# A change to a kernel

A Trainium2 kernel in Tile. Each change is traced through the code before it is run; then its result is given, and at the end why.

## The inputs

The reference program's inputs, by name, type and shape:

~~~text
x: float32 [4, 512, 512]
ctx_2048: float32 [4, 64, 512]
itok_Sx4_0_63: int32 [512, 4]
g_xattn: float32 [2]
g_ffn: float32 [2]
L0_xattn_desc_router: float32 [64, 512]
L0_xattn_W_q: float32 [512, 512]
L0_xattn_b_q: float32 [512]
L0_ffn_gate_w: float32 [32, 512]
L0_ffn_bias: float32 [32]
L0_ffn_w_gate: float32 [32, 256, 512]
L0_ffn_w_up: float32 [32, 256, 512]
L0_ffn_w_down: float32 [32, 512, 256]
L0_ffn_sg: float32 [256, 512]
L0_ffn_su: float32 [256, 512]
L0_ffn_sd: float32 [512, 256]
L1_ffn_router_w: float32 [8, 512]
L1_ffn_gate_w: float32 [8, 512, 352]
L1_ffn_up_w: float32 [8, 512, 352]
L1_ffn_down_w: float32 [8, 352, 512]
L1_ffn_s_gate_w: float32 [512, 704]
L1_ffn_s_gate_b: float32 [704]
L1_ffn_s_up_w: float32 [512, 704]
L1_ffn_s_up_b: float32 [704]
L1_ffn_s_down_w: float32 [704, 512]
L1_ffn_s_down_b: float32 [512]
~~~

## The kernel

This version passes the check below. Parts that the changes do not touch are left out, as marked.

~~~python
import math
from contextlib import ExitStack
import concourse.bass as bass
import concourse.tile as tile
from concourse import mybir
from concourse._compat import with_exitstack
from concourse.masks import make_identity
F32 = mybir.dt.float32
I32 = mybir.dt.int32
AF = mybir.ActivationFunctionType
ALU = mybir.AluOpType
AX = mybir.AxisListType
PSUM = bass.MemoryType.PSUM
DRAM = bass.MemoryType.DRAM
P = 128
B, S, D = 4, 512, 512
T = B * S
NT = T // P
TB = S // P
DC = D // P
N = 64
KSET = 4
HEADS = 16
HD = D // HEADS
# ... lines 25 to 27 left out
HC = CAP - P
NT2 = 3 * E0 // 2
NSLOT = E0 * CAP
# ... lines 31 to 33 left out
NROW = 9
NYK = 6
NW = 3
WROW = 2 * DC * I1
GROUPS = [[TB * b + g for b in range(B)] for g in range(TB)]
EARLY = 2
PLACE = {t: (g, j) for g, ts in enumerate(GROUPS) for j, t in enumerate(ts)}
EPS = 1e-5
BIG = 3.0e38
SENT = -3.3e38
HIT = 3.3e38
EXP = [1.000000032258689, 0.4999999419164143, 0.16666430800008777, 0.041668004726484326,
       0.008374195651311374, 0.0013843606757282282]
ATANH = [2.0000000079251326, 0.6666631453227477, 0.4002491838338203, 0.2796046659571802,
         0.28179035143824765]
@with_exitstack
def flamingo_gated(
# ... lines 51 to 54 left out
    gate0T, bias0, wgu0, wd0, wsgu0, wsd0,
    gate1T, wgu1, wd1, wsg1, wsu1, wsd1, sgb1, sub1, sdb1,
    out,
):
    nc = tc.nc
    V, A, G, PE = nc.vector, nc.scalar, nc.gpsimd, nc.tensor
    const = ctx.enter_context(tc.tile_pool(name="const", bufs=1))
    dram = ctx.enter_context(tc.tile_pool(name="dram", bufs=1, space=DRAM))
    sm = ctx.enter_context(tc.tile_pool(name="sm", bufs=2))
    work = ctx.enter_context(tc.tile_pool(name="work", bufs=2))
    ps_t = ctx.enter_context(tc.tile_pool(name="ps_t", bufs=2, space=PSUM))
    ps = ctx.enter_context(tc.tile_pool(name="ps", bufs=2, space=PSUM))
    h_dram = dram.tile([T, D + E0], F32, name="h_dram")
    y_dram = dram.tile([NSLOT + P, D], F32, name="y_dram")
    cnt_dram = dram.tile([(NT + 1) * E0, P], F32, name="cnt_dram")
    h4_dram = dram.tile([T, D], F32, name="h4_dram")
    slot_dram = dram.tile([E1 * T, 2], F32, name="slot_dram")
    y4_dram = dram.tile([2 * T, D], F32, name="y4_dram")
    xs = [const.tile([P, D], F32, name=f"x{t}") for t in range(NT)]
    lnT = [const.tile([P, DC, S], F32, name=f"lnT{g}") for g in range(B)]
    descT_sb = const.tile([P, DC, N], F32, name="descT_sb")
    nc.sync.dma_start(out=descT_sb, in_=descT)
    wq_sb = []
    for ec in range(DC):
        wq = work.tile([P, D], F32, name=f"wq{ec}", tag="row", bufs=NROW)
        nc.sync.dma_start(out=wq, in_=w_q[ec * P : (ec + 1) * P, :])
        wq_sb.append(wq)
    itok_sb = const.tile([P, TB, KSET], I32, name="itok_sb")
    nc.sync.dma_start(out=itok_sb, in_=itok.rearrange("(s p) k -> p s k", p=P))
    bq_sb = const.tile([P, DC], F32, name="bq_sb")
    nc.sync.dma_start(out=bq_sb, in_=b_q)
    gx = const.tile([P, 2], F32, name="gx")
    nc.sync.dma_start(out=gx, in_=g_xattn.partition_broadcast(P))
    gf = const.tile([P, 2], F32, name="gf")
    nc.sync.dma_start(out=gf, in_=g_ffn.partition_broadcast(P))
    ctx_sb = const.tile([P, B // 2, D], F32, name="ctx_sb")
    gate0_sb = const.tile([P, DC, E0], F32, name="gate0_sb")
    bias0_sb = const.tile([P, E0], F32, name="bias0_sb")
    gate1_sb = const.tile([P, DC, E1], F32, name="gate1_sb")
# ... lines 94 to 107 left out
    ident = const.tile([P, P], F32, name="ident")
    make_identity(nc, ident)
    ones = const.tile([P, P], F32, name="ones")
    V.memset(ones, 1.0)
    tri = const.tile([P, P], F32, name="tri")
# ... lines 113 to 116 left out
    inv_n = const.tile([P, P], F32, name="inv_n")
    V.memset(inv_n, 1.0 / N)
    tokid = const.tile([P, NT], I32, name="tokid")
    G.iota(tokid, pattern=[[P, NT]], base=0, channel_multiplier=1)
    tok1 = const.tile([P, NT], F32, name="tok1")
    G.tensor_scalar(tok1, tokid, 1.0, None, ALU.add)
    scope12 = ExitStack()
    sm12 = scope12.enter_context(tc.tile_pool(name="sm12", bufs=1))
    tri1 = sm12.tile([P, P], F32, name="tri1")
    G.tensor_tensor(tri1, tri, ident, ALU.add)
    ident2 = sm12.tile([P, N], F32, name="ident2")
    G.tensor_tensor(ident2, ident[:, :N], ident[:, N:], ALU.add)
    iota_i = sm12.tile([P, N], I32, name="iota_i")
    G.iota(iota_i, pattern=[[1, N]], base=0, channel_multiplier=0)
    iota_f = sm12.tile([P, N], F32, name="iota_f")
    G.tensor_copy(iota_f, iota_i)
    NQ = NT2 // 3
    slot_no = const.tile([P, NQ, 3], F32, name="slot_no")
    for r in range(3):
        G.tensor_scalar(
            slot_no[:, :, r], tok1[:, 0:1].to_broadcast([P, NQ]), -1.0 + (P if r == 1 else 0), None, ALU.add
        )
    G.tensor_scalar(slot_no[HC:, :, 1], slot_no[HC:, :, 1], -float(HC), None, ALU.add)
    odd = const.tile([P, NQ, 3], F32, name="odd")
# ... lines 141 to 143 left out
    expert_i = sm12.tile([P, NQ, 3], I32, name="expert_i")
    G.iota(expert_i, pattern=[[2, NQ], [0, 3]], base=0, channel_multiplier=0)
    expert = const.tile([P, NQ, 3], F32, name="expert")
    G.tensor_copy(expert, expert_i)
    G.tensor_tensor(expert, expert, odd, ALU.add)
    neg4e = const.tile([P, NQ, 3], F32, name="neg4e")
    G.tensor_scalar(neg4e, expert, -float(P // E0), None, ALU.mult)
    zrow_i = sm12.tile([P, NQ, 2], I32, name="zrow_i")
    G.iota(zrow_i, pattern=[[-3 * P, NQ], [-2 * P, 2]], base=NSLOT, channel_multiplier=1)
    zrow = sm12.tile([P, NQ, 2], F32, name="zrow")
    G.tensor_copy(zrow, zrow_i)
    back = sm12.tile([P, NQ, 2], F32, name="back")
    G.memset(back, 0.0)
    G.memset(back[:, :, 1], float(CAP))
    wbuf = [const.tile([P, WROW + 3 * D], F32, name=f"wbuf{w}") for w in range(NW)]
    def rsqrt_near(y, w, a):
        q = w[1]
        V.tensor_scalar(y.bitcast(I32), a.bitcast(I32), -0.5, 1597463007.0, ALU.mult, ALU.add)
        V.tensor_tensor(w[0], y, y, ALU.mult)
        V.tensor_tensor(w[0], w[0], a, ALU.mult)
        V.tensor_scalar(q, w[0], 0.375, -1.25, ALU.mult, ALU.add)
        V.tensor_tensor(q, q, w[0], ALU.mult)
        V.scalar_tensor_tensor(y, q, 1.875, y, ALU.add, ALU.mult)
    def rsqrt(a, n, tag):
        y = sm.tile([P, n], F32, name=f"rs_{tag}", tag=f"rs_{n}")
        w = sm.tile([P, 2, n], F32, name=f"rw_{tag}", tag=f"rw_{n}")
        rsqrt_near(y, (w[:, 0], w[:, 1]), a)
        w = w[:, 0]
        V.tensor_tensor(w, y, y, ALU.mult)
        V.scalar_tensor_tensor(w, w, -0.5, a, ALU.mult, ALU.mult)
        V.scalar_tensor_tensor(y, w, 1.5, y, ALU.add, ALU.mult)
        return y
    def exp_parts(e, c, m, q):
        magic = 12582912.0
        V.tensor_scalar(c, c, -87.0, None, ALU.max)
        V.tensor_scalar(m, c, 1.4426950408889634, magic, ALU.mult, ALU.add)
        V.tensor_scalar(m, m, magic, None, ALU.subtract)
        V.scalar_tensor_tensor(c, m, -0.693359375, c, ALU.mult, ALU.add)
        V.scalar_tensor_tensor(c, m, 2.12194440e-4, c, ALU.mult, ALU.add)
        V.tensor_scalar(q, c, EXP[-1], None, ALU.mult)
        for a in EXP[-2::-1]:
            V.scalar_tensor_tensor(q, q, a, c, ALU.add, ALU.mult)
        V.tensor_scalar(c.bitcast(I32), m, 127.0, 8388608.0, ALU.add, ALU.mult)
        V.scalar_tensor_tensor(e, q, 1.0, c, ALU.add, ALU.mult)
    def exp_neg(e, a, n, tag):
        m = sm.tile([P, n], F32, name=f"em_{tag}", tag=f"em_{tag}")
        q = sm.tile([P, n], F32, name=f"eq_{tag}", tag=f"eq_{tag}")
        exp_parts(e, a, m, q)
    def normalize(dst, t, mv, rstd, j):
        V.tensor_scalar(dst, xs[t], mv[:, j, 0:1], rstd[:, j : j + 1], ALU.subtract, ALU.mult)
    def transposed(dst, src, name, part=slice(0, P)):
        pt = ps_t.tile([P, DC, P], F32, name=name, tag="pt")
        for c in range(DC):
            PE.transpose(pt[:, c, :], src[:, c * P : (c + 1) * P], ident)
        A.copy(dst, pt[:, :, part])
    def top_picks(s, k, width, v8, rep, mr):
        n = s.shape[1]
        for j in range(n):
            V.max(out=v8[:, j, :], in_=s[:, j, :width])
        V.tensor_copy(rep[:, :, :k], v8[:, :, :k])
        for j in range(n):
            V.match_replace(
                out=mr[:, j, :], in_to_replace=rep[:, j, :], in_values=s[:, j, :], imm_value=HIT
            )
    before = ExitStack()
    ENG = mybir.EngineType
    before.enter_context(tc.manual_schedule(engines={ENG.PE, ENG.DVE, ENG.Activation}))
    inv_sqrt_d = 1.0 / math.sqrt(D)
    NP = 2 * TB
    def tiles2(p):
        return [GROUPS[2 * p + a][k] for k in range(B) for a in range(2)]
    zero = work.tile([P, D], F32, name="zero", tag="row", bufs=NROW)
    G.memset(zero, 0.0)
    full = sm12.tile([E0, P], F32, name="full")
# ... lines 218 to 221 left out
    chain = sm12.tile([P, 7, NP * E0], F32, name="chain")
    flat = chain.rearrange("p a n -> p (a n)")
    itok_f = sm12.tile([P, TB, KSET], F32, name="itok_f")
    V.tensor_copy(itok_f, itok_sb)
    mask, bm = chain[:, 0, :].rearrange("p (g n) -> p g n", n=N), sm12.tile([P, TB, N], F32, name="bm")
    for g in range(TB):
        V.tensor_scalar(mask[:, g, :], iota_f, itok_f[:, g, 0:1], None, ALU.is_equal)
        for k in range(1, KSET):
            V.scalar_tensor_tensor(
                mask[:, g, :], iota_f, itok_f[:, g, k : k + 1], mask[:, g, :], ALU.is_equal, ALU.max
            )
    V.tensor_scalar(bm, mask, 1.0, BIG, ALU.subtract, ALU.mult)
    pm = ps.tile([P, D], F32, name="pm", tag="g")
    for ec in range(2):
# ... lines 236 to 240 left out
    pb = ps.tile([1, N], F32, name="pb", tag="u")
# ... lines 242 to 245 left out
    msum = sm12.tile([P, 1], F32, name="msum")
    mrow = work.tile([P, D], F32, name="mrow", tag="sg")
# ... lines 248 to 250 left out
    bq_desc = sm12.tile([1, N], F32, name="bq_desc")
    V.tensor_copy(bq_desc, pb)
    pmt = ps.tile([P, DC + 1, N], F32, name="pmt", tag="u")
# ... lines 254 to 256 left out
    mT = sm12.tile([P, DC, N], F32, name="mT")
# ... lines 258 to 262 left out
    s1 = sm12.tile([P, NP, N + 6], F32, name="s1")
    G.memset(s1[:, :, N:], SENT)
    v1, rep1 = [sm12.tile([P, NP, 8], F32, name=n) for n in ("v1", "rep1")]
    G.memset(rep1, SENT)
    PARTS = [[0], [1], [2, 3]]
    stats1, scores1, wa1, gates1 = {}, {}, {}, {}
    def tiles1(u):
        return [t for g in PARTS[u] for t in GROUPS[g]]
    def look1(u):
        n = len(tiles1(u))
        s6 = sm12.tile([P, n, 6], F32, name=f"s61_{u}", tag="s61")
        mv = stats1[u] = sm12.tile([P, n, 2], F32, name=f"mv1_{u}", tag=f"mv1_{u}")
        for j, t in enumerate(tiles1(u)):
            V.bn_stats(s6[:, j, :], xs[t])
            V.bn_aggr(mv[:, j, :], s6[:, j, :])
    def score1(p):
        pss = ps.tile([P, S], F32, name=f"pss{p}", tag="g")
# ... lines 280 to 285 left out
        sT = work.tile([P, S], F32, name=f"sT{p}", tag="sg")
        A.copy(sT, pss)
        scores1[p] = ps_t.tile([P, B, 2 * N], F32, name=f"pst{p}", tag="pt")
        for k in range(B):
            PE.transpose(scores1[p][:, k, :], sT[:, k * P : (k + 1) * P], ident)
    def pick1(u):
        na = len(PARTS[u])
        n = B * na
        a = sm12.tile([P, 5, n], F32, name=f"a1_{u}", tag="a1", bufs=2)
# ... lines 295 to 309 left out
        top_picks(s, 2, N, v, rep1[:, :n], mr)
        V.tensor_tensor(d, v[:, :, 1], v[:, :, 0], ALU.subtract)
        exp_parts(r, d, m, q)
        V.tensor_scalar(d, r, 1.0, None, ALU.add)
        V.reciprocal(d, d)
        V.tensor_scalar(d, d, gx[:, 0:1], None, ALU.mult)
        wa = wa1[u] = sm12.tile([P, n, N], F32, name=f"wa{u}", tag=f"wa{n}")
# ... lines 317 to 320 left out
    norms2 = [sm12.tile([P, 5, NP], F32, name=f"n2_{p}") for p in range(2)]
    def mix1(u):
# ... lines 323 to 325 left out
        pw = ps_t.tile([P, na, 2, P], F32, name=f"pw{u}", tag="pt")
# ... lines 327 to 330 left out
        wT = work.tile([P, 2, 2, P], F32, name=f"wT{u}", tag="xnT", bufs=3)
        A.copy(wT[:, :na], pw)
        def sums(kk, a):
            for r in range(2):
                k = 2 * kk + r
                j, i = B * a + k, 2 * k + off + a
                t = tiles1(u)[j]
                po = ps.tile([P, D], F32, name=f"po1_{t}", tag="ou"[(kk * na + a) % 2])
                h = slice(r * N, (r + 1) * N)
                PE.matmul(po, lhsT=wT[h, a, kk, :], rhs=ctx_sb[h, kk, :], start=True, stop=True)
                V.scalar_tensor_tensor(
                    xs[t], po, gates1[u][:, j : j + 1], xs[t], ALU.mult, ALU.add, accum_out=a5[:, 4, i : i + 1]
                )
        def means(c):
            V.tensor_scalar(a5[:, 0, c], a5[:, 4, c], -1.0 / D, None, ALU.mult)
        def squares(i):
            t = tiles2(p)[i]
            sq = work.tile([P, S], F32, name=f"sq{t}", tag="sg")
            A.activation(sq, xs[t], AF.Square, bias=a5[:, 0, i : i + 1], accum_out=a5[:, 1, i : i + 1])
        for h in range(na):
            for kk, a in [(h, 0), (h, 1)] if na == 2 else [(0, 0), (1, 0)]:
                sums(kk, a)
            yield
            some = range(4 * h, 4 * h + 4) if na == 2 else range(off, NP, 2)
            means(slice(some[0], some[-1] + 1, some[1] - some[0]))
            for i in some:
                squares(i)
            yield
    def cols(t):
        g, j = PLACE[t]
        return lnT[g][:, :, j * P : (j + 1) * P]
    def norm2(p):
        nm, ss, va, nb, _ = [norms2[p][:, j, :] for j in range(5)]
        V.tensor_scalar(va, ss, 1.0 / D, EPS, ALU.mult, ALU.add)
        rs = rsqrt(va, NP, f"b{p}")
        V.tensor_tensor(nb, nm, rs, ALU.mult)
        norms2[p] = rs, nb
    def turn2(p):
        rs, nb = norms2[p]
        for j, t in enumerate(tiles2(p)):
            h = work.tile([P, D], F32, name=f"h{t}", tag="row", bufs=NROW)
            V.tensor_scalar(h, xs[t], rs[:, j : j + 1], nb[:, j : j + 1], ALU.mult, ALU.add)
            nc.sync.dma_start(out=h_dram[t * P : (t + 1) * P, :D], in_=h)
            transposed(cols(t), h, f"pth{t}")
    lgs = {}
    def logits2(p):
        pl = ps.tile([P, S], F32, name=f"pl{p}", tag="u")
# ... lines 378 to 383 left out
        lT = work.tile([P, S], F32, name=f"lT{p}", tag="sg")
        A.copy(lT[: 2 * E0, :], pl[: 2 * E0, :])
        plt = ps_t.tile([P, B, 2 * E0], F32, name=f"plt{p}", tag="pt")
        for k in range(B):
            PE.transpose(plt[:, k, :], lT[: 2 * E0, k * P : (k + 1) * P], ident[: 2 * E0, : 2 * E0])
        lgs[p] = sm12.tile([P, NP * E0], F32, name=f"lg{p}", tag="lg", bufs=2)
        A.copy(lgs[p], plt.rearrange("p k e -> p (k e)"))
    s2 = sm12.tile([P, NP, E0 + 2], F32, name="s2")
    G.memset(s2[:, :, E0:], SENT)
    v2, rep2 = [sm12.tile([P, NP, 8], F32, name=n) for n in ("v2", "rep2")]
    G.memset(rep2, SENT)
    sel2 = sm12.tile([P, B, TB, E0], F32, name="sel2")
    rows2 = sm12.tile([P, B, TB, E0], F32, name="rows2")
    G.memset(rows2[:, :, 0, :], 0.0)
    def gate2(p):
# ... lines 399 to 426 left out
        if p == 0:
            V.tensor_copy(rows2[:, :, 1, :], sel2[:, :, 0, :])
            V.tensor_tensor(rows2[:, :, 2, :], sel2[:, :, 0, :], sel2[:, :, 1, :], ALU.add)
        else:
            V.tensor_tensor(rows2[:, :, 3, :], rows2[:, :, 2, :], sel2[:, :, 2, :], ALU.add)
        yield
        sc4 = sc.rearrange("p (k a) e -> p k a e", a=2)
        V.tensor_tensor(sc4, sc4, sel, ALU.mult)
        r = sm12.tile([P, NP], F32, name=f"r2_{p}", tag="r2")
# ... lines 436 to 438 left out
        wts = sm12.tile([P, B, 2, E0], F32, name=f"wts{p}", tag="wts")
# ... lines 440 to 445 left out
    def load_w0(w, wgu_d, wd_d):
        wgu = wbuf[w % NW][:, : 2 * DC * I0].rearrange("p (c i) -> p c i", c=DC)
        wd = wbuf[w % NW][:, 2 * DC * I0 :][:, : I0 // P * D].rearrange("p (c d) -> p c d", d=D)
        nc.sync.dma_start(out=wgu, in_=wgu_d)
        nc.sync.dma_start(out=wd, in_=wd_d)
        return wgu, wd
    lim = const.tile([P, 2], F32, name="lim")
# ... lines 453 to 456 left out
    def shared0(g, wgu, wd, early):
        it = work.tile([P, I0 // P, S], F32, name=f"it0s_{g}", tag="it")
        for ic in range(I0 // P):
            pg = ps.tile([P, S], F32, name=f"pg0s_{g}_{ic}", tag="g")
            pu = ps.tile([P, S], F32, name=f"pu0s_{g}_{ic}", tag="u")
# ... lines 462 to 467 left out
            sg = work.tile([P, 512], F32, name=f"sg0s_{g}_{ic}", tag="sg")
            A.activation(sg, pg, AF.Silu)
            if early:
                A.mul(it[:, ic, :], pu, gf[:, 0:1])
                G.tensor_tensor(it[:, ic, :], it[:, ic, :], sg, ALU.mult)
                G.tensor_scalar(it[:, ic, :], it[:, ic, :], lim[:, 0:1], lim[:, 1:2], ALU.min, ALU.max)
            else:
                V.scalar_tensor_tensor(it[:, ic, :], sg, gf[:, 0:1], pu, ALU.mult, ALU.mult)
                V.tensor_scalar(it[:, ic, :], it[:, ic, :], lim[:, 0:1], lim[:, 1:2], ALU.min, ALU.max)
            yield
        for j, t in enumerate(GROUPS[g]):
            po = ps.tile([P, D], F32, name=f"po0s_{t}", tag="o")
# ... lines 480 to 486 left out
            if early:
                A.copy(xs[t], po)
            else:
                V.tensor_tensor(xs[t], po, xs[t], ALU.add)
            if j % 2 == 1:
                yield
    def run(steps):
        for _ in steps:
            pass
# ... lines 496 to 501 left out
    next(mix[0])
    next(mix[0])
    score1(1)
    run(pick1(1))
    look1(2)
    next(mix[1])
    next(mix[1])
    pick = pick1(2)
    next(pick)
    norm2(0)
    turn2(0)
    run(pick)
    logits2(0)
    for _ in range(2):
        next(mix[2])
        next(mix[2])
    route0, route1 = gate2(0), gate2(1)
    early0, early1 = [shared0(g, *ws0, True) for g in range(EARLY)]
    next(early0)
    next(route0)
    norm2(1)
    next(early0)
    turn2(1)
    run(route0)
    logits2(1)
    run(early0)
    next(early1)
    next(early1)
    for _ in range(4):
        next(route1)
    upto = sm12.tile([P, B + 1, E0], F32, name="upto")
    G.memset(upto[:, 0, :], 0.0)
    row_sum = sm12.tile([P, B, E0], F32, name="row_sum")
    V.tensor_tensor(row_sum, rows2[:, :, 3, :], sel2[:, :, 3, :], ALU.add)
    for k in range(B):
        V.tensor_tensor(upto[:, k + 1, :], upto[:, k, :], row_sum[:, k, :], ALU.add)
    V.tensor_tensor(rows2, rows2, upto[:, :B, None, :].to_broadcast([P, B, TB, E0]), ALU.add)
    ptot = ps.tile([P, NT, E0], F32, name="ptot", tag="g")
    prior = rows2.rearrange("p k j e -> p (k j) e")
    PE.matmul(ptot[:, : NT - 1, :], lhsT=ones, rhs=prior[:, 1:, :], start=True, stop=True)
    PE.matmul(ptot[:, NT - 1, :], lhsT=ones, rhs=upto[:, B, :], start=True, stop=True)
    run(route1)
    pcnt = ps.tile([P, B, P], F32, name="pcnt", tag="u")
    for k in range(B):
        PE.matmul(pcnt[:, k, :], lhsT=sel2[:, k, :, :], rhs=tri1, start=True, stop=False)
        PE.matmul(pcnt[:, k, :], lhsT=rows2[:, k, :, :], rhs=ones, start=False, stop=True)
    counts = work.tile([P, B, P], F32, name="counts", tag="row", bufs=NROW)
    A.copy(counts, pcnt)
    nc.sync.dma_start(out=cnt_dram[: NT * E0, :].rearrange("(k p) t -> p k t", p=P), in_=counts)
    ppos = ps.tile([P, NT, E0], F32, name="ppos", tag="o")
    PE.matmul(ppos, lhsT=tri, rhs=sel2.rearrange("p k j e -> p (k j) e"), start=True, stop=False)
    PE.matmul(ppos, lhsT=ones, rhs=prior, start=False, stop=True)
    ended = flat[:, : NT * E0]
    in_tile = sm12.tile([P, 2, E0], F32, name="in_tile")
    for h in range(2):
        V.tensor_scalar(ended, ptot.rearrange("p t e -> p (t e)"), slot_no[:, 0, h : h + 1], None, ALU.is_le)
        V.tensor_reduce(in_tile[:, h, :], ended.rearrange("p (t e) -> p e t", e=E0), AX.X, ALU.add)
    lookf = sm12.tile([P, NQ, 3], F32, name="lookf")
    for r, h, s_, p_ in ((0, 0, 0, slice(0, P)), (2, 0, 1, slice(0, P)), (1, 1, 0, slice(0, HC)), (1, 1, 1, slice(HC, P))):
        V.scalar_tensor_tensor(
            lookf[p_, :, r], in_tile[p_, h, s_::2], float(E0), expert[p_, :, r], ALU.mult, ALU.add
        )
    look2 = const.tile([P, NT2], I32, name="look2")
    V.tensor_copy(look2, lookf.rearrange("p q r -> p (q r)"))
    tok2 = const.tile([P, NT2], F32, name="tok2")
    V.scalar_tensor_tensor(
        tok2, lookf.rearrange("p q r -> p (q r)"), float(P // E0), neg4e.rearrange("p q r -> p (q r)"),
        ALU.mult, ALU.add,
    )
    slots2 = slot_no.rearrange("p q r -> p (q r)")
    get2 = const.tile([P, NT2], I32, name="get2")
    rows_of = const.tile([P, NT, 8], I32, name="rows_of")
    key2, kept2 = [
        chain[:, j : j + 2, :].rearrange("p a n -> p (a n)").rearrange("p (t e) -> p t e", e=E0) for j in (2, 4)
    ]
    back_, zrow_ = [
        v.rearrange("p q s -> p (q s)")[:, None, :].to_broadcast([P, NT, E0]) for v in (back, zrow)
    ]
    V.scalar_tensor_tensor(key2, ppos, float(P), back_, ALU.is_ge, ALU.mult)
    V.tensor_tensor(key2, key2, ppos, ALU.subtract)
    V.scalar_tensor_tensor(
        kept2, ppos, float(CAP), sel2.rearrange("p k j e -> p (k j) e"), ALU.is_lt, ALU.mult
    )
    V.tensor_tensor(key2, key2, zrow_, ALU.add)
    V.tensor_tensor(key2, key2, kept2, ALU.mult)
    run(early1)
    before.close()
    by_hand = ExitStack()
    by_hand.enter_context(tc.manual_schedule(engines={ENG.PE, ENG.DVE}))
    loop = ExitStack()
    loop.enter_context(tc.manual_schedule(engines={ENG.Pool}))
    weights, rows0, xbTs, sgs, its = {}, {}, {}, {}, {}
    def parts0(i):
        q, r = divmod(i, 3)
        if r == 1:
            return [(slice(0, HC), 2 * q), (slice(HC, P), 2 * q + 1)]
        return [(slice(0, P), 2 * q + r // 2)]
    def weights0(i):
        for _, e in parts0(i):
            if e not in weights:
                weights[e] = load_w0(1 + e, wgu0[e], wd0[e])
    FIND = [range(0, 2), range(2, 4)] + [range(i, i + 4) for i in range(4, NT2, 4)]
    found = {}
    def find0(k):
        found[k] = work.tile([P, 4, P], F32, name=f"found{k}", tag="xn")
        for j, i in enumerate(FIND[k]):
            G.indirect_dma_start(
                out=found[k][:, j, :],
                out_offset=None,
                in_=cnt_dram[:, :],
                in_offset=bass.IndirectOffsetOnAxis(ap=look2[:, i : i + 1], axis=0),
                bounds_check=(NT + 1) * E0 - 1,
                oob_is_err=False,
            )
            yield
    def count0(k):
        c, n, f = slice(FIND[k][0], FIND[k][-1] + 1), len(FIND[k]), found.pop(k)
        V.tensor_tensor(f[:, :n], f[:, :n], slots2[:, c, None].to_broadcast([P, n, P]), ALU.is_le)
        tok = tok2[:, c]
        ct = sm.tile([P, 4], F32, name=f"ct{k}", tag="ct")
        V.tensor_reduce(ct[:, :n], f[:, :n], AX.X, ALU.add)
        V.tensor_tensor(tok, tok, ct[:, :n], ALU.add)
        V.tensor_scalar(get2[:, c], tok, float(T - 1), None, ALU.min)
    def get0(i):
        rows0[i] = work.tile([P, D + E0], F32, name=f"xb{i}", tag="row", bufs=NROW)
        G.indirect_dma_start(
            out=rows0[i],
            out_offset=None,
            in_=h_dram[:, :],
            in_offset=bass.IndirectOffsetOnAxis(ap=get2[:, i : i + 1], axis=0),
            bounds_check=T - 1,
            oob_is_err=False,
        )
    def in0(i):
        xbTs[i] = work.tile([P, DC, P], F32, name=f"xbT{i}", tag="xnT", bufs=3)
        transposed(xbTs[i], rows0[i], f"ptb{i}")
    def up0(i):
        xbT, xb = xbTs.pop(i), rows0.pop(i)
        gu = ps.tile([P, 2 * I0], F32, name=f"gu{i}", tag="g")
        for c in range(DC):
            for p_, e in parts0(i):
                PE.matmul(
                    gu[p_, :], lhsT=xbT[:, c, p_], rhs=weights[e][0][:, c, :],
                    start=(c == 0), stop=(c == DC - 1),
                )
        sg = work.tile([P, 512], F32, name=f"sgb{i}", tag="sg")
        A.activation(sg[:, :I0], gu[:, :I0], AF.Silu)
        for p_, e in parts0(i):
            V.scalar_tensor_tensor(
                sg[p_, :I0], gu[p_, I0:], xb[p_, D + e : D + e + 1], sg[p_, :I0], ALU.mult, ALU.mult
            )
        sgs[i] = sg
    def turn0(i):
        pt = ps.tile([P, I0 // P, P], F32, name=f"ptj{i}", tag="u")
        sg = sgs.pop(i)
        for ic in range(I0 // P):
            PE.transpose(pt[:, ic, :], sg[:, ic * P : (ic + 1) * P], ident)
        its[i] = work.tile([P, I0 // P, P], F32, name=f"itb{i}", tag="it")
        A.copy(its[i], pt)
    def down0(i):
        it = its.pop(i)
        po = ps.tile([P, D], F32, name=f"pob{i}", tag="o")
        for ic in range(I0 // P):
            for p_, e in parts0(i):
                PE.matmul(
                    po[p_, :], lhsT=it[:, ic, p_], rhs=weights[e][1][:, ic, :],
                    start=(ic == 0), stop=(ic == I0 // P - 1),
                )
        y = work.tile([P, D], F32, name=f"y{i}", tag="row", bufs=NROW)
        V.tensor_copy(y, po)
        return y
    def mean3(b):
        pmn = ps.tile([P, D], F32, name=f"pmn{b}", tag="o")
        h = slice(b % 2 * N, (b % 2 + 1) * N)
        PE.matmul(pmn, lhsT=inv_n[h, :], rhs=ctx_sb[h, b // 2, :], start=True, stop=True)
        for t in range(b * TB, (b + 1) * TB):
            n = N if t % TB == TB - 1 else P
            V.scalar_tensor_tensor(xs[t][:n, :], pmn[:n, :], gx[:n, 1:2], xs[t][:n, :], ALU.mult, ALU.add)
    for i in range(3):
        weights0(i)
    for k in range(2):
        run(find0(k))
    count0(0)
    get0(0)
    get0(1)
    count0(1)
    get0(2)
    get0(3)
    run(find0(2))
    k2 = sm12.tile([P, NT, 8], F32, name="k2")
    for t in range(NT):
        V.max(out=k2[:, t, :], in_=key2[:, t, :])
    V.tensor_scalar(rows_of, k2, -1.0, zrow[:, 0, 0:1], ALU.mult, ALU.add)
    in0(0)
    up0(0)
    in0(1)
    turn0(0)
    for i in range(NT2):
        if i + 1 < NT2:
            up0(i + 1)
        if i + 2 < NT2:
            in0(i + 2)
        k = i // 4 + 2
        if i % 4 == 0 and k < len(FIND):
            count0(k)
            find = find0(k + 1) if k + 1 < len(FIND) else iter(())
        if i + 4 < NT2:
            get0(i + 4)
        next(find, None)
        y = down0(i)
        if i + 3 < NT2:
            weights0(i + 3)
        nc.sync.dma_start(out=y_dram[i * P : (i + 1) * P, :], in_=y)
        if i < B:
            mean3(i)
        if i + 1 < NT2:
            turn0(i + 1)
    ws0 = load_w0(1 + E0, wsgu0, wsd0)
    scope12.close()
    c4 = ctx.enter_context(tc.tile_pool(name="c4", bufs=1))
    def views4(w):
        wgu = wbuf[w % NW][:, :WROW].rearrange("p (a c i) -> p a c i", a=2, c=DC)
        return wgu, wbuf[w % NW][:, WROW:].rearrange("p (c d) -> p c d", d=D)
    chunks = [(0, P), (P, P), (2 * P, I1 - 2 * P)]
    def load_shared4(u, w):
        wgu, wd = views4(w)
        nc.sync.dma_start(out=wgu[:, 0], in_=wsg1[u])
        nc.sync.dma_start(out=wgu[:, 1], in_=wsu1[u])
        wd_d = wsd1[u]
        nc.sync.dma_start(out=wd[:, 0:2, :], in_=wd_d[0 : 2 * P, :].rearrange("(c p) d -> p c d", p=P))
        nc.sync.dma_start(out=wd[: I1 - 2 * P, 2, :], in_=wd_d[2 * P :, :])
        if u == 0:
            nc.sync.dma_start(out=wd[I1 - 2 * P : I1 - 2 * P + 1, 2, :], in_=sdb1[None, :])
    W4 = 2 + E0
    sm4 = ctx.enter_context(tc.tile_pool(name="sm4", bufs=2))
    s4 = c4.tile([P, TB, E1 + 6], F32, name="s4")
    v84 = c4.tile([P, TB, 8], F32, name="v84")
    mr4 = c4.tile([P, TB, E1 + 6], F32, name="mr4")
    rep4 = c4.tile([P, TB, 8], F32, name="rep4")
    sel4 = c4.tile([P, TB, E1], F32, name="sel4")
    G.memset(s4[:, :, E1:], SENT)
    G.memset(rep4, SENT)
    total4 = c4.tile([P, E1], F32, name="total4")
    G.memset(total4, 0.0)
    base_i = c4.tile([P, E1], I32, name="base_i")
    G.iota(base_i, pattern=[[-T, E1]], base=E1 * T, channel_multiplier=0)
    base4 = c4.tile([P, E1], F32, name="base4")
    G.tensor_copy(base4, base_i)
    ent = c4.tile([P, NT, 2, 2], F32, name="ent")
    ent_i = c4.tile([P, NT, 2], I32, name="ent_i")
    for k in range(2):
        G.iota(
            ent_i[:, :, k].rearrange("p (g j) -> p g j", g=B), pattern=[[P, B], [TB * P, TB]], base=1 + k * T,
            channel_multiplier=1,
        )
    G.tensor_copy(ent[:, :, :, 0], ent_i)
    cmask = c4.tile([P, N], F32, name="cmask")
    for h in range(2):
        G.affine_select(
            out=cmask[h * N : (h + 1) * N, :], in_=ones[h * N : (h + 1) * N, :N], compare_op=ALU.is_ge,
            fill=0.0, base=0, pattern=[[-1, N]], channel_multiplier=1,
        )
    tile_i = c4.tile([P, NT4], I32, name="tile_i")
    G.iota(tile_i, pattern=[[1, NT4]], base=0, channel_multiplier=0)
    loop.close()
    stats4 = {}
    def sums4(g, *js):
        if g not in stats4:
            stats4[g] = [sm4.tile([P, TB, n], F32, name=f"{a}4_{g}", tag=f"{a}4") for a, n in (("s6", 6), ("mv", 2))]
        s6, mv = stats4[g]
        for j in js:
            t = GROUPS[g][j]
            for k in range(K0):
                yk = c4.tile([P, D], F32, name=f"yk{t}_{k}", tag="yk", bufs=NYK)
                G.indirect_dma_start(
                    out=yk,
                    out_offset=None,
                    in_=y_dram[:, :],
                    in_offset=bass.IndirectOffsetOnAxis(ap=rows_of[:, t, k : k + 1], axis=0),
                    bounds_check=NSLOT + P - 1,
                    oob_is_err=False,
                )
                V.tensor_tensor(xs[t], xs[t], yk, ALU.add)
            if g < B - 1:
                look4(g, j)
    def look4(g, j):
        s6, mv = stats4[g]
        V.bn_stats(s6[:, j, :], xs[GROUPS[g][j]])
        V.bn_aggr(mv[:, j, :], s6[:, j, :])
    def rstd4(g, tag):
        a = sm4.tile([P, TB], F32, name=f"va4_{g}{tag}", tag="va4")
        V.tensor_scalar(a, stats4[g][1][:, :, 1], EPS, None, ALU.add)
        return rsqrt(a, TB, f"ln4_{g}{tag}")
    rows4n = {}
    def norm4(g):
        mv, rstd = stats4[g][1], rstd4(g, "d")
        for j, t in enumerate(GROUPS[g]):
            rows4n[t] = work.tile([P, D], F32, name=f"xn4_{t}", tag="row", bufs=NROW)
            normalize(rows4n[t], t, mv, rstd, j)
            A.dma_start(out=h4_dram[t * P : (t + 1) * P, :], in_=rows4n[t])
    def turn_in4(g):
        for t in GROUPS[g]:
            transposed(cols(t), rows4n.pop(t), f"pt4_{t}")
    def logits4(g):
        pl = ps.tile([P, TB, E1], F32, name=f"pl4_{g}", tag="u")
        for j, t in enumerate(GROUPS[g]):
            for c in range(DC):
                PE.matmul(
                    pl[:, j, :], lhsT=cols(t)[:, c, :], rhs=gate1_sb[:, c, :],
                    start=(c == 0), stop=(c == DC - 1),
                )
        def take():
            V.tensor_copy(s4[:, :, :E1], pl)
            for j in range(TB):
                V.max(out=v84[:, j, :], in_=s4[:, j, :E1])
            V.tensor_copy(rep4[:, :, :2], v84[:, :, :2])
            for j in range(TB):
                V.match_replace(
                    out=mr4[:, j, :], in_to_replace=rep4[:, j, :], in_values=s4[:, j, :], imm_value=HIT
                )
            V.tensor_scalar(sel4, mr4[:, :, :E1], HIT, None, ALU.is_equal)
        return take
    def places4(g):
        pc = ps.tile([P, 2, TB, E1], F32, name=f"pc4_{g}", tag="u")
        for k, w_ in enumerate((ones, tri)):
            PE.matmul(pc[:, k], lhsT=w_, rhs=sel4, start=True, stop=True)
        return pc[:, 0], pc[:, 1]
    def route4(g, ptot, pp):
        pos = sm4.tile([P, TB, E1], F32, name=f"pos4_{g}", tag="pos4")
        for j in range(TB):
            V.tensor_tensor(pos[:, j, :], total4, pp[:, j, :], ALU.add)
            V.tensor_tensor(total4, total4, ptot[:, j, :], ALU.add)
        key = sm4.tile([P, TB, E1], F32, name=f"key4_{g}", tag="key4")
        V.scalar_tensor_tensor(
            key, pos, -1.0, base4[:, None, :].to_broadcast([P, TB, E1]), ALU.mult, ALU.add
        )
        V.tensor_tensor(key, key, sel4, ALU.mult)
        k8 = sm4.tile([P, TB, 8], F32, name=f"k84_{g}", tag="k84")
        for j in range(TB):
            V.max(out=k8[:, j, :], in_=key[:, j, :])
        slot = sm4.tile([P, TB, 2], I32, name=f"slot4_{g}", tag="slot4")
        V.tensor_scalar(slot, k8[:, :, 0:2], -1.0, float(E1 * T), ALU.mult, ALU.add)
        p = sm4.tile([P, TB, E1], F32, name=f"p4_{g}", tag="p4")
        a = sm4.tile([P, TB, E1], F32, name=f"a4_{g}", tag="a4")
        V.tensor_tensor(a, s4[:, :, :E1], v84[:, :, 0:1].to_broadcast([P, TB, E1]), ALU.subtract)
        exp_neg(p.rearrange("p t e -> p (t e)"), a.rearrange("p t e -> p (t e)"), TB * E1, "d")
        V.tensor_tensor(p, p, sel4, ALU.mult)
        r = sm4.tile([P, TB], F32, name=f"r4_{g}", tag="r4")
        V.tensor_reduce(r, p, AX.X, ALU.add)
        V.reciprocal(r, r)
        V.tensor_scalar(r, r, gf[:, 1:2], None, ALU.mult)
        V.tensor_tensor(p, p, r[:, :, None].to_broadcast([P, TB, E1]), ALU.mult)
        for k in range(2):
            V.tensor_tensor(a, key, k8[:, :, k : k + 1].to_broadcast([P, TB, E1]), ALU.is_equal)
            V.tensor_tensor(a, a, p, ALU.mult)
            V.tensor_reduce(ent[:, g * TB : (g + 1) * TB, k, 1], a, AX.X, ALU.add)
        for j in range(TB):
            for k in range(2):
                i = G.indirect_dma_start(
                    out=slot_dram[:, :],
                    out_offset=bass.IndirectOffsetOnAxis(ap=slot[:, j, k : k + 1], axis=0),
                    in_=ent[:, g * TB + j, k, :],
                    in_offset=None,
                    bounds_check=E1 * T - 1,
                    oob_is_err=False,
                )
                tc.declare_no_dep(i.ins, group="slot4", reason="slots are distinct")
                tc.add_to_no_dep_group("slot4", i.ins)
    load_shared4(0, W4)
    cneg = c4.tile([P, N], F32, name="cneg")
    V.tensor_scalar(cneg, cmask, 1.0, 10000.0, ALU.subtract, ALU.mult)
    inv_sqrt_hd = 1.0 / math.sqrt(HD)
    def keys3(b):
        kb = c4.tile([P, DC, 4, N], F32, name=f"kb{b}", tag="kb", bufs=2)
        vb = c4.tile([P, HEADS // 2, 2, HD], F32, name=f"vb{b}", tag="vb", bufs=2)
        nc.sync.dma_start(out=kb, in_=kblk[b])
        nc.sync.dma_start(out=vb, in_=vblk[b])
        return kb, vb
    def stage3(pair):
        bs = (2 * pair, 2 * pair + 1)
        kbs, vbs = zip(*[keys3(b) for b in bs])
        last = GROUPS[B - 1][2 * pair : 2 * pair + 2]
        mv, rstd = stats4[B - 1][1], stats3[0]
        qs = []
        for j, t in enumerate(last):
            q = work.tile([P, D], F32, name=f"q{t}", tag="xn")
            normalize(q, t, mv, rstd, 2 * pair + j)
            qs.append(q)
        yield
        qT2 = work.tile([P, 2, DC, N], F32, name=f"qT{pair}", tag="xnT", bufs=3)
        qTs = [qT2[:, j] for j in range(2)]
        for qT, q, t in zip(qTs, qs, last):
            transposed(qT, q, f"ptq{t}", part=slice(P - N, P))
        yield
        at = lnT[B - 1][:, 0:2, :].rearrange("p c (h k) -> p (c h) k", k=N)
        aT = lnT[B - 1][:, 2:4, :].rearrange("p c (r m) -> p (c r) m", m=P)
        pqs = []
        for half in range(2):
            pq = ps.tile([P, 8, N], F32, name=f"pq{pair}_{half}", tag="g")
            for j, b in enumerate(bs):
                for cc in range(2):
                    c = 2 * half + cc
                    PE.matmul(
                        pq[j * N : (j + 1) * N, 4 * cc : 4 * cc + 4, :],
                        lhsT=qTs[j][:, c, :], rhs=kbs[j][:, c, :, :], start=True, stop=True,
                    )
            pqs.append(pq)
        yield
        for half, pq in enumerate(pqs):
            V.scalar_tensor_tensor(
                at[:, 8 * half : 8 * half + 8, :], pq, inv_sqrt_hd,
                cmask[:, None, :].to_broadcast([P, 8, N]), ALU.mult, ALU.mult,
            )
        V.tensor_tensor(at, at, cneg[:, None, :].to_broadcast([P, HEADS, N]), ALU.add)
        mx = sm.tile([P, HEADS], F32, name=f"mx{pair}", tag="mx")
        V.tensor_reduce(mx, at, AX.X, ALU.max)
        V.tensor_tensor(at, at, mx[:, :, None].to_broadcast([P, HEADS, N]), ALU.subtract)
        A.activation(at, at, AF.Exp)
        yield
        V.tensor_reduce(mx, at, AX.X, ALU.add)
        V.reciprocal(mx, mx)
        V.tensor_tensor(at, at, mx[:, :, None].to_broadcast([P, HEADS, N]), ALU.mult)
        yield
        for half in range(2):
            pt = ps_t.tile([P, 4, P], F32, name=f"pta{pair}_{half}", tag="pt")
            for r in range(4):
                h0 = 8 * half + 2 * r
                PE.transpose(pt[:, r, :], at[:, h0 : h0 + 2, :].rearrange("p h k -> p (h k)"), ident)
            A.copy(aT[:, 4 * half : 4 * half + 4, :], pt)
        pas = []
        for j, b in enumerate(bs):
            pa = ps.tile([P, D], F32, name=f"pa{b}", tag="o")
            for r in range(HEADS // 2):
                PE.matmul(
                    pa[N:P, r * 2 * HD : (r + 1) * 2 * HD],
                    lhsT=aT[:, r, j * N : (j + 1) * N], rhs=vbs[j][:, r, :, :], start=True, stop=True,
                )
            pas.append(pa)
        yield
        for t, pa in zip(last, pas):
            V.scalar_tensor_tensor(xs[t][N:, :], pa[N:, :], gx[N:, 1:2], xs[t][N:, :], ALU.mult, ALU.add)
        yield
    gb_sb = c4.tile([P, 2, 3], F32, name="gb_sb")
    ub_sb = c4.tile([P, 2, 3], F32, name="ub_sb")
    nc.sync.dma_start(out=gb_sb, in_=sgb1)
    nc.sync.dma_start(out=ub_sb, in_=sub1)
    def shared4(u, w, g):
        wgu, wd = views4(w)
        it = work.tile([P, 3, S], F32, name=f"it1_{u}_{g}", tag="it")
        extra = 1 if u == 0 else 0
        if extra:
            G.memset(it[I1 - 2 * P : I1 - 2 * P + 1, 2, :], 1.0)
        for ic, (i0, ni) in enumerate(chunks):
            pg = ps.tile([P, S], F32, name=f"pg1_{u}_{g}_{ic}", tag="g")
            pu = ps.tile([P, S], F32, name=f"pu1_{u}_{g}_{ic}", tag="u")
            for a, p_ in enumerate((pg, pu)):
                for c in range(DC):
                    PE.matmul(
                        p_[:ni, :], lhsT=wgu[:, a, c, i0 : i0 + ni], rhs=lnT[g][:, c, :],
                        start=(c == 0), stop=(c == DC - 1),
                    )
            yield
            sg = work.tile([P, S], F32, name=f"sg1_{u}_{g}_{ic}", tag="sg")
            A.activation(sg[:ni, :], pg[:ni, :], AF.Silu, bias=gb_sb[:ni, u, ic : ic + 1])
            V.scalar_tensor_tensor(
                it[:ni, ic, :], pu[:ni, :], ub_sb[:ni, u, ic : ic + 1], sg[:ni, :], ALU.add, ALU.mult
            )
            yield
        for j, t in enumerate(GROUPS[g]):
            po = ps.tile([P, D], F32, name=f"po1_{u}_{t}", tag="o")
            for ic, (_, ni) in enumerate(chunks):
                k = ni + (extra if ic == 2 else 0)
                PE.matmul(
                    po, lhsT=it[:k, ic, j * P : (j + 1) * P], rhs=wd[:k, ic, :],
                    start=(ic == 0), stop=(ic == 2),
                )
            V.scalar_tensor_tensor(xs[t], po, gf[:, 1:2], xs[t], ALU.mult, ALU.add)
            if u == 1:
                nc.sync.dma_start(out=out[t * P : (t + 1) * P, :], in_=xs[t])
            yield
    stats3 = []
    d0, d1, d2, d3 = dense = [shared4(0, W4, g) for g in range(B)]
    att0, att1 = [stage3(pair) for pair in range(2)]
    def step(gen, n=1):
        for _ in range(n):
            next(gen)
    late2, late3 = [shared0(g, *ws0, False) for g in (2, 3)]
    run(late2)
    sums4(0, 0, 1)
    step(late3)
    sums4(0, 2)
    step(late3)
    step(late3)
    sums4(0, 3)
    step(late3)
    norm4(0)
    turn_in4(0)
    step(d0, 2)
    sums4(1, 0)
    step(d0, 2)
    sums4(1, 1)
    step(d0, 2)
    sums4(1, 2)
    step(d0, 2)
    sums4(1, 3)
    step(d0, 2)
    norm4(1)
    take = logits4(0)
    turn_in4(1)
    take()
    step(d1, 2)
    sums4(3, 0)
    counts = places4(0)
    step(d1, 2)
    sums4(3, 1)
    route4(0, *counts)
    step(d1, 2)
    sums4(3, 2)
    step(d1, 2)
    sums4(3, 3)
    step(d1, 2)
    for j in range(TB):
        look4(3, j)
    stats3.append(rstd4(3, "c"))
    take = logits4(1)
    step(att0)
    step(att1)
    step(att0)
    take()
    step(att1)
    step(att0)
    step(att1)
    counts = places4(1)
    step(att0, 2)
# ... lines 1036 to 1064 left out
    plan = c4.tile([P, 2, E1], F32, name="plan")
    magic = 12582912.0
    ntl, first = plan[:, 0, :], plan[:, 1, :]
    V.tensor_scalar(ntl, total4, 1.0 / P, 0.5 - 1.0 / (2 * P), ALU.mult, ALU.add)
    V.tensor_scalar(ntl, ntl, magic, magic, ALU.add, ALU.subtract)
    V.memset(first, 0.0)
    for e in range(1, E1):
        V.tensor_tensor(first[:, e : e + 1], first[:, e - 1 : e], ntl[:, e - 1 : e], ALU.add)
    eid = c4.tile([P, NT4], F32, name="eid")
    same = c4.tile([P, NT4], F32, name="same")
    tile_f = c4.tile([P, NT4], F32, name="tile_f")
    tile_c = c4.tile([P, NT4], F32, name="tile_c")
    V.tensor_copy(tile_f, tile_i)
    V.tensor_copy(tile_c, tile_i)
    part_f = c4.tile([P, 1], F32, name="part_f")
# ... lines 1080 to 1087 left out
    column, more = tile_f, c4.tile([P, NT4], F32, name="more")
# ... lines 1089 to 1091 left out
    pick4 = c4.tile([P, NT4], F32, name="pick4")
    V.tensor_scalar(pick4, column, part_f, None, ALU.is_equal)
    step(d2, 5)
    tab4 = c4.tile([P, P, 2], F32, name="tab4")
    nc.sync.dma_start(out=tab4, in_=slot_dram.rearrange("(c p) k -> c p k", p=P))
    pslot = ps.tile([P, 2, NT4], F32, name="pslot", tag="u")
    for k in range(2):
        PE.matmul(pslot[:, k, :], lhsT=tab4[:, :, k], rhs=pick4, start=True, stop=True)
    slots = c4.tile([P, 2, NT4], F32, name="slots")
    V.tensor_copy(slots, pslot)
    gat4 = c4.tile([P, NT4], I32, name="gat4")
    put4 = c4.tile([P, NT4], I32, name="put4")
    gatf, putf = column, pick4
    V.tensor_scalar(gatf, slots[:, 0, :], 1.0, 1.0, ALU.max, ALU.subtract)
    V.tensor_scalar(putf, gatf, float(T), -float(T), ALU.is_ge, ALU.mult)
    V.tensor_tensor(gat4, gatf, putf, ALU.add)
    V.tensor_scalar(putf, slots[:, 0, :], 0.0, float(4 * T), ALU.is_equal, ALU.mult)
    V.scalar_tensor_tensor(put4, slots[:, 0, :], -1.0, putf, ALU.add, ALU.add)
    wrow = c4.tile([P, NT4], I32, name="wrow")
    V.scalar_tensor_tensor(wrow, same, float(4 * E1 * P), eid, ALU.mult, ALU.add)
    run(d2)
    def gather(out_, src, idx, n):
        G.indirect_dma_start(
            out=out_,
            out_offset=None,
            in_=src[:, :],
            in_offset=bass.IndirectOffsetOnAxis(ap=idx, axis=0),
            bounds_check=n - 1,
            oob_is_err=False,
        )
    xrs, xrTs, sgs, its = {}, {}, {}, {}
    def weights4(i):
        wgu, wd = views4(W4 + 1 + i)
        gather(wgu.rearrange("p a c i -> p (a c i)"), wgu1, wrow[:, i : i + 1], E1 * P)
        gather(wd.rearrange("p c d -> p (c d)"), wd1, wrow[:, i : i + 1], E1 * P)
    def rows4(i):
        xrs[i] = work.tile([P, D], F32, name=f"xr{i}", tag="row", bufs=NROW)
        gather(xrs[i], h4_dram, gat4[:, i : i + 1], T)
    def in4(i):
        xrTs[i] = work.tile([P, DC, P], F32, name=f"xrT{i}", tag="xnT", bufs=3)
        transposed(xrTs[i], xrs.pop(i), f"ptr{i}")
    def up4(i):
        (wgu, _), xbT = views4(W4 + 1 + i), xrTs.pop(i)
        pg = ps.tile([P, I1], F32, name=f"pgr{i}", tag="g")
        pu = ps.tile([P, I1], F32, name=f"pur{i}", tag="u")
        for a, p_ in enumerate((pg, pu)):
            for c in range(DC):
                PE.matmul(p_, lhsT=xbT[:, c, :], rhs=wgu[:, a, c, :], start=(c == 0), stop=(c == DC - 1))
        sg = work.tile([P, 512], F32, name=f"sgr{i}", tag="sg")
        A.activation(sg[:, :I1], pg, AF.Silu)
        V.scalar_tensor_tensor(sg[:, :I1], pu, slots[:, 1, i : i + 1], sg[:, :I1], ALU.mult, ALU.mult)
        sgs[i] = sg
    def turn4(i):
        pt = ps_t.tile([P, 3, P], F32, name=f"pti{i}", tag="pt")
        it = work.tile([P, 3, P], F32, name=f"itr{i}", tag="it")
        sg = sgs.pop(i)
        for ic, (i0, ni) in enumerate(chunks):
            PE.transpose(pt[:ni, ic, :], sg[:, i0 : i0 + ni], ident)
        A.copy(it[:, 0:2, :], pt[:, 0:2, :])
        A.copy(it[: I1 - 2 * P, 2, :], pt[: I1 - 2 * P, 2, :])
        its[i] = it
    def down4(i):
        (_, wd), it = views4(W4 + 1 + i), its.pop(i)
        po = ps.tile([P, D], F32, name=f"por{i}", tag="o")
        for ic, (i0, ni) in enumerate(chunks):
            PE.matmul(po, lhsT=it[:ni, ic, :], rhs=wd[:ni, ic, :], start=(ic == 0), stop=(ic == 2))
        yr = work.tile([P, D], F32, name=f"yr{i}", tag="row", bufs=NROW)
# ... lines 1159 to 1178 left out
    for i in range(NT4):
# ... lines 1180 to 1188 left out
        if i + 1 < NT4:
            turn4(i + 1)
    by_hand.close()
    load_shared4(1, W4 + 1 + NT4)
    for t in [t for ts in GROUPS for t in ts]:
        for k in range(2):
            yr = work.tile([P, D], F32, name=f"y4_{t}_{k}", tag="row", bufs=NROW)
# ... lines 1196 to 1200 left out
def _host_layout(i):
    import numpy as np
    def k_major(w):
        w = np.asarray(w)
        *lead, k, m = w.shape
        w = w.reshape(*lead, k // P, P, m)
        return np.ascontiguousarray(np.moveaxis(w, -3, -2))
    def t(w):
        return np.swapaxes(np.asarray(w), -1, -2)
    def halves(w):
        w = np.asarray(w)
        return np.moveaxis(w.reshape(w.shape[0], 2, I1), 1, 0)
    def beside(g, u):
        return np.concatenate([t(g), t(u)], axis=-1)
    def by_chunk(v):
        v = np.pad(np.asarray(v).reshape(2, I1), ((0, 0), (0, 3 * P - I1)))
        return np.ascontiguousarray(v.reshape(2, 3, P).transpose(2, 0, 1))
    c = np.ascontiguousarray
    ctxs = np.asarray(i["ctx_2048"])
    kblk = np.zeros((B, 4, HD, DC, 4, N), ctxs.dtype)
    vblk = np.zeros((B, 2, N, HEADS // 2, 2, HD), ctxs.dtype)
    for j in range(4):
        kblk[:, j, :, :, j] = ctxs.reshape(B, N, DC, 4, HD)[:, :, :, j].transpose(0, 3, 2, 1)
    for j in range(2):
        vblk[:, j, :, :, j] = ctxs.reshape(B, N, HEADS // 2, 2, HD)[:, :, :, j]
    kblk = kblk.reshape(B, P, DC, 4, N)
    vblk = vblk.reshape(B, P, HEADS // 2, 2, HD)
    return {
        "x": c(np.asarray(i["x"]).reshape(T, D)),
# ... lines 1230 to 1254 left out
        "wsd1": c(np.asarray(i["L1_ffn_s_down_w"]).reshape(2, I1, D)),
        "sgb1": by_chunk(i["L1_ffn_s_gate_b"]),
        "sub1": by_chunk(i["L1_ffn_s_up_b"]),
        "sdb1": c(np.asarray(i["L1_ffn_s_down_b"])),
    }
def kernel(**inputs):
# ... lines 1261 to 1264 left out
    for name, a in _host_layout(inputs).items():
        arrays[f"in_{name}_dram"] = a
        args.append(
            nc.dram_tensor(f"in_{name}_dram", a.shape, mybir.dt.from_np(a.dtype), kind="ExternalInput").ap()
        )
    args.append(nc.dram_tensor("out_0_dram", (T, D), F32, kind="ExternalOutput").ap())
# ... lines 1271 to 1275 left out
~~~

## The check

Each version is built for the chip and then run in the instruction-level simulator with its race detector on. The run must end, and the outputs must be finite and agree with the reference within bounds. A version can fail by a data race, a semaphore race, a deadlock, NaN or inf, wrong values, a read of memory that it has not written, or a refusal by the build. The simulator fills memory that was never written with NaN and refuses most reads of bytes that still belong to an earlier tile. Tile gives a tile its slot at its first write; tiles of one tag take their slots in the order in which the code first writes them, while other ready work may be reordered; a deadlock over slots is found when the kernel is built.

## Change 1, to the kernel above

~~~diff
--- before.py
+++ after.py
@@ -589,7 +589,7 @@
     by_hand = ExitStack()
     by_hand.enter_context(tc.manual_schedule(engines={ENG.PE, ENG.DVE}))
     loop = ExitStack()
-    loop.enter_context(tc.manual_schedule(engines={ENG.Pool}))
+    loop.enter_context(tc.manual_schedule(engines={ENG.Pool, ENG.SP}))
     weights, rows0, xbTs, sgs, its = {}, {}, {}, {}, {}
     def parts0(i):
         q, r = divmod(i, 3)
@@ -763,7 +763,6 @@
         )
     tile_i = c4.tile([P, NT4], I32, name="tile_i")
     G.iota(tile_i, pattern=[[1, NT4]], base=0, channel_multiplier=0)
-    loop.close()
     stats4 = {}
     def sums4(g, *js):
         if g not in stats4:
@@ -868,18 +867,25 @@
                 tc.declare_no_dep(i.ins, group="slot4", reason="slots are distinct")
                 tc.add_to_no_dep_group("slot4", i.ins)
     load_shared4(0, W4)
-    cneg = c4.tile([P, N], F32, name="cneg")
-    V.tensor_scalar(cneg, cmask, 1.0, 10000.0, ALU.subtract, ALU.mult)
-    inv_sqrt_hd = 1.0 / math.sqrt(HD)
+    gb_sb = c4.tile([P, 2, 3], F32, name="gb_sb")
+    ub_sb = c4.tile([P, 2, 3], F32, name="ub_sb")
+    nc.sync.dma_start(out=gb_sb, in_=sgb1)
+    nc.sync.dma_start(out=ub_sb, in_=sub1)
     def keys3(b):
         kb = c4.tile([P, DC, 4, N], F32, name=f"kb{b}", tag="kb", bufs=2)
         vb = c4.tile([P, HEADS // 2, 2, HD], F32, name=f"vb{b}", tag="vb", bufs=2)
         nc.sync.dma_start(out=kb, in_=kblk[b])
         nc.sync.dma_start(out=vb, in_=vblk[b])
         return kb, vb
+    pairs3 = [(2 * pair, 2 * pair + 1) for pair in range(2)]
+    kv3 = {b: keys3(b) for b in pairs3[0]}
+    loop.close()
+    cneg = c4.tile([P, N], F32, name="cneg")
+    V.tensor_scalar(cneg, cmask, 1.0, 10000.0, ALU.subtract, ALU.mult)
+    inv_sqrt_hd = 1.0 / math.sqrt(HD)
     def stage3(pair):
-        bs = (2 * pair, 2 * pair + 1)
-        kbs, vbs = zip(*[keys3(b) for b in bs])
+        bs = pairs3[pair]
+        kbs, vbs = zip(*[kv3[b] if b in kv3 else keys3(b) for b in bs])
         last = GROUPS[B - 1][2 * pair : 2 * pair + 2]
         mv, rstd = stats4[B - 1][1], stats3[0]
         qs = []
@@ -941,10 +947,6 @@
         for t, pa in zip(last, pas):
             V.scalar_tensor_tensor(xs[t][N:, :], pa[N:, :], gx[N:, 1:2], xs[t][N:, :], ALU.mult, ALU.add)
         yield
-    gb_sb = c4.tile([P, 2, 3], F32, name="gb_sb")
-    ub_sb = c4.tile([P, 2, 3], F32, name="ub_sb")
-    nc.sync.dma_start(out=gb_sb, in_=sgb1)
-    nc.sync.dma_start(out=ub_sb, in_=sub1)
     def shared4(u, w, g):
         wgu, wd = views4(w)
         it = work.tile([P, 3, S], F32, name=f"it1_{u}_{g}", tag="it")
~~~

### Trace

1. The hunks in order:
   - `loop` takes `{ENG.Pool, ENG.SP}` where it took Pool alone, so every `nc.sync` DMA inside `loop` is issued in code order.
   - `loop.close()` leaves its place after the `tile_i` iota.
   - `gb_sb` and `ub_sb`, each [P,2,3] in `c4`, and their two DMAs move up to just after `load_shared4(0, W4)`.
   - `pairs3` and `kv3` are new. `keys3(0)` and `keys3(1)` run there (tags `kb` and `vb`, bufs=2), then `loop.close()`. `cneg` and `inv_sqrt_hd` follow.
   - `stage3` takes `bs` from `pairs3` and uses `kv3[b]` when present, else `keys3(b)`.
   - The old `gb_sb`/`ub_sb` block goes.

2. SP order in the main loop. `weights0(0..2)` load experts 0 and 1 (w=1, 2, so wbuf[1] and wbuf[2]). Trip i then gives `weights0(i + 3)`, then the write of y(i). Can a weight load wait on something behind it? At i=0, `weights0(3)` loads e=2 into wbuf[0], whose earlier users, if any, lie before the loop. At i=1, `weights0(4)` has e=2 and e=3. e=3 is w=4, wbuf[1], last held by e=0, whose last reader is `down0(1)`, written just above it. At i=2, parts0(5) is e=3, already loaded. At i=4, `weights0(7)` adds e=5, w=6, wbuf[0], held by e=2, last read in `down0(4)`. Each load waits only on code above it.

3. Does `down0(i)` need an SP DMA placed later? Its y takes a "row" slot out of NROW=9. In the steady loop the tag runs xb(i+4), y(i), so nine tiles before y(i) is xb(i), read by `up0(i)` in trip i-1. Nine before xb(i+4) is y(i-5), whose write is issued in trip i-5. The load ahead of that write, `weights0(i-2)`, waits at most on `down0(i-5)`. No edge points forward. Early trips take slots from `h`, `counts` and the like, whose DMAs precede `loop`. The last trips issue only y writes, since `if i + 3 < NT2` stops the loads.

4. The tail of SP in `loop`: `ws0` goes into wbuf[(1+E0)%3], last held by expert E0-3. `load_shared4(0, W4)` goes into wbuf[(2+E0)%3], last held by expert E0-2. Both readers are main-loop matmuls. `ws0` is next read by `late2`/`late3`, from the third buffer position, so the two loads do not meet.

5. Could the early `kb`/`vb` DMAs land on live bytes? `c4` is opened after `scope12.close()`, and `c4` tiles were already written there by Pool (`G.memset(s4...)`). A tile gets its slot at its first write, and Tile adds the wait for the earlier accessors. Those include loop work such as `k2` and `rows_of`, all above. No tag, shape or bufs changes, so the space total is unchanged.

6. Slot order for `kb`: the first writes remain 0, 1, 2, 3. kb2 and kb3 are written in the first step of `att1` and need kb0 and kb1, read in the third step of `att0`. The calls run att0, att1, att0, att1, att0, att1, so the `pq` matmuls of att0 precede those of att1 on hand-ordered PE. By then SP is no longer hand-ordered, because `loop.close()` comes before any `step(att1)`. For `vb`, vb2 needs the `pa` matmuls of att0, which do not need att1's V.
   The DMAs of kb2 may sit waiting on SP; does anything att0 needs come from SP after them? kb0, vb0, kb1 and vb1 are issued already, so nothing in the printed att0 does.

7. Names: `keys3` closes over `kblk` and `c4`, both defined. `kv3` holds keys 0 and 1; b=2 and 3 fall to `keys3(b)`. `cmask`, read by `cneg`, is written on Pool before; V stays under `by_hand`, and the only user of `cneg` is `stage3`, after it. `gb_sb`/`ub_sb` are written before `shared4` reads them.

8. Is `ENG.SP` a legal member? The Trainium skill lists SP among the engines, beside Activation and Pool, names this enum already uses. `loop` is still closed inside `by_hand`, as a nested set.

9. Races: the change alters issue order only, and the waits come from the accesses. The Trainium skill says that DMAs on one queue are not ordered at completion. The y_dram write and the later gathers through `rows_of` still depend through the tile, not through SP order.

10. Weighing: the riskiest new access is the early in-order load chain ending in `kb`, where a forward wait would lock SP. Steps 2 to 4 show every wait pointing to earlier code, closed by `y = down0(i)` standing above `weights0(i + 3)`. The forecast is a pass.

Verdict before the run: it passes the check (chance of passing: 87 in 100).

### Result

The version passed the check.

## Why change 1 passed

A near version deadlocked:

~~~text
DeadlockException: Deadlock detected!
Tile vb2_3853 (needed by I-3855, InstDMACopy from kernel.py::878) is waiting for a slot of tag 'vb' of pool 'c4' (bufs=2); all of that tag's slots are held by vb0_3841, vb1_3845.
Tile yk10_0_4074 (needed by I-4077, InstDMACopy from kernel.py::776) is waiting for a slot of tag 'yk' of pool 'c4' (bufs=6); all of that tag's slots are held by yk6_0_4010, yk6_1_4015, yk6_2_4020, yk6_3_4025, yk6_4_4030, yk6_5_4035.
If the tiles on a line above must be live at the same time, raise bufs= for their tag or give some of them another tag.
  line 1271, in kernel: with tile.TileContext(nc) as tc:
~~~

From that version to this one (the hunks that bear on the fault; 2 others are left out):

~~~diff
--- before.py
+++ after.py
@@ -588,7 +588,7 @@
     before.close()
     by_hand = ExitStack()
-    by_hand.enter_context(tc.manual_schedule(engines={ENG.PE, ENG.DVE, ENG.SP}))
+    by_hand.enter_context(tc.manual_schedule(engines={ENG.PE, ENG.DVE}))
     loop = ExitStack()
-    loop.enter_context(tc.manual_schedule(engines={ENG.Pool}))
+    loop.enter_context(tc.manual_schedule(engines={ENG.Pool, ENG.SP}))
     weights, rows0, xbTs, sgs, its = {}, {}, {}, {}, {}
     def parts0(i):
@@ -764,5 +764,4 @@
     tile_i = c4.tile([P, NT4], I32, name="tile_i")
     G.iota(tile_i, pattern=[[1, NT4]], base=0, channel_multiplier=0)
-    loop.close()
     stats4 = {}
     def sums4(g, *js):
@@ -878,7 +878,13 @@
         nc.sync.dma_start(out=vb, in_=vblk[b])
         return kb, vb
+    pairs3 = [(2 * pair, 2 * pair + 1) for pair in range(2)]
+    kv3 = {b: keys3(b) for b in pairs3[0]}
+    loop.close()
+    cneg = c4.tile([P, N], F32, name="cneg")
+    V.tensor_scalar(cneg, cmask, 1.0, 10000.0, ALU.subtract, ALU.mult)
+    inv_sqrt_hd = 1.0 / math.sqrt(HD)
     def stage3(pair):
-        bs = (2 * pair, 2 * pair + 1)
-        kbs, vbs = zip(*[keys3(b) for b in bs])
+        bs = pairs3[pair]
+        kbs, vbs = zip(*[kv3[b] if b in kv3 else keys3(b) for b in bs])
         last = GROUPS[B - 1][2 * pair : 2 * pair + 2]
         mv, rstd = stats4[B - 1][1], stats3[0]
~~~

The place most easily broken is the K and V loads of the second attention pair. `step(att1)` first runs `keys3(2)` and `keys3(3)`, which write kb2, vb2, kb3, vb3 in that order, with `bufs=2` per tag. vb2 needs vb0's slot, freed by att0's `pa` matmuls. Those are att0's sixth step. The printed calls bring att0 only to its fifth after att1's `pq`, so on hand-ordered PE `pa` stands behind that `pq`, which reads kb3.

If SP is hand-ordered too, kb3 waits behind vb2, and the cycle closes: vb2, `pa` of att0, `pq` of att1, kb3, vb2. The near version had `ENG.SP` in `by_hand`, and its message shows vb2_3853 waiting on vb0_3841 and vb1_3845. The yk10_0 line is likely a consequence: the adds that free the yk6 tiles sit on hand-ordered DVE, presumably behind work that waits for the stalled PE; the lines that place them are left out. The message does not name kb3; the code gives that link.

Here SP is ordered only within `loop`, and `loop.close()` follows `kv3 = {b: keys3(b) for b in pairs3[0]}`. Pair 0 takes free slots; kb3 may later pass vb2. The rule, slots plus fixed order, comes from the code and the message.

On a chip. No chip run of this version is shown, and a pass in the simulator leaves that open.

The trace in hindsight. The forecast was right. Step 6 decided it: "`loop.close()` comes before any `step(att1)`" is the true safeguard. Yet its answer on what att0 needs, "nothing in the printed att0 does", is false: att0's `pa` follows att1's `pq` on PE, and that reads kb3, loaded after vb2. Step 10 then credits `y = down0(i)`, which does not guard this cycle.

Step 5 names `rows_of` beside `k2`, but that tile is a `const.tile`, never released by `scope12.close()`; only the instruction that writes it touches the reused bytes, by reading `k2` and `zrow`. Step 4's "third buffer position" is wrong: ws0 is read from `wbuf[(1+E0)%3]`, where it was loaded, and that is `wbuf[0]`, since the shapes of `counts` and `cnt_dram` make E0 32.

The wbuf and "row" counts of steps 2 and 3 recount correctly. The pass settles their doubt about forward waits on SP.

To carry over. When a change puts a DMA queue into hand order, list its loads in code order and check whether one waiting for a slot stands ahead of a load that another hand-ordered engine needs before it can free that slot.
